# A change to a kernel

A Trainium2 kernel in Tile for eight cores. Each change is traced through the code before it is run; then its result is given, and at the end why.

## The inputs

From the reference program:

~~~python
kernel_name = 'mk_prb_d1_jaxref_r8_14e9fd'
_drawn_inputs = setup_float32
def setup_float32(seed: int=0):
    np.random.seed(seed)
    _w = jnp.asarray
    def _L0_attn_setup():
        import jax, jax.numpy as jnp
        import numpy as np
        B, T = (4, 256)
        D_MODEL = 128
        N_HEADS = 8
        HEAD_DIM = 32
        KV_LRANK = 64
        def _orthogonalize_per_head(w):
            chunks = w.reshape(N_HEADS, HEAD_DIM, D_MODEL)
            def ns(m):
                A = m @ m.T
                Bm = 1.5 * jnp.eye(HEAD_DIM, dtype=m.dtype) - 0.5 * A
                return Bm @ m
            return jax.vmap(ns)(chunks).reshape(w.shape)
        key = jax.random.key(0)
        ks = jax.random.split(key, 6)
        def lin(k, out_dim, in_dim):
            bound = 1.0 / np.sqrt(in_dim)
            return jax.random.uniform(k, (out_dim, in_dim), jnp.float32, -bound, bound)
        Wq = _orthogonalize_per_head(lin(ks[0], N_HEADS * HEAD_DIM, D_MODEL))
        return {'x': jax.random.normal(ks[1], (B, T, D_MODEL), jnp.float32), 'Wq': Wq, 'Wkv_down': lin(ks[2], KV_LRANK, D_MODEL), 'Wk_up': lin(ks[3], N_HEADS * HEAD_DIM, KV_LRANK), 'Wv_up': lin(ks[4], N_HEADS * HEAD_DIM, KV_LRANK), 'Wo': lin(ks[5], D_MODEL, N_HEADS * HEAD_DIM)}
    _L0_attn_in = _L0_attn_setup()
    def _L0_ffn_setup():
        import jax, jax.numpy as jnp
        import numpy as np
        TOP_K = 2
        key = jax.random.key(0)
        ks = jax.random.split(key, 5)
        B, T, D, F, E = (2, 256, 128, 512, 8)
        x = jax.random.normal(ks[0], (B, T, D), dtype=jnp.float32)
        router_w = jax.random.normal(ks[1], (D, E + 1), dtype=jnp.float32) * 0.02
        router_b = jax.random.normal(ks[2], (E + 1,), dtype=jnp.float32) * 0.02
        w1 = jax.random.normal(ks[3], (E, D, F), dtype=jnp.float32) * 0.02
        w2 = jax.random.normal(ks[4], (E, F, D), dtype=jnp.float32) * 0.02
        return {'x': x, 'router_w': router_w, 'router_b': router_b, 'w1': w1, 'w2': w2}
    _L0_ffn_in = _L0_ffn_setup()
    _d = {'L0_attn_x': _L0_attn_in['x'], 'L0_attn_Wq': _L0_attn_in['Wq'], 'L0_attn_Wkv_down': _L0_attn_in['Wkv_down'], 'L0_attn_Wk_up': _L0_attn_in['Wk_up'], 'L0_attn_Wv_up': _L0_attn_in['Wv_up'], 'L0_attn_Wo': _L0_attn_in['Wo'], 'L0_ffn_router_w': _L0_ffn_in['router_w'], 'L0_ffn_router_b': _L0_ffn_in['router_b'], 'L0_ffn_w1': _L0_ffn_in['w1'], 'L0_ffn_w2': _L0_ffn_in['w2']}
    _x0 = _d['L0_attn_x']
    _d['L0_attn_x'] = jax.random.normal(jax.random.fold_in(jax.random.key(0), 1), (4, 1024, 128), dtype=_x0.dtype)
    del _x0
    return _d
def setup_float32(seed=0):
    import zlib
    import numpy as np
    out = dict(_drawn_inputs(seed))
    spreads = {}
    factors = {'L0_attn_Wq': 7.567,
     'L0_attn_Wkv_down': 7.632,
     'L0_attn_Wk_up': 7.562,
     'L0_attn_Wv_up': 6.046,
     'L0_attn_Wo': 6.062,
     'L0_ffn_router_b': 36.296,
     'L0_ffn_w1': 45.68,
     'L0_ffn_w2': 41.517,
     'L0_ffn_router_w': 8.0}
    for name, (base, spread) in spreads.items():
        noise = np.random.default_rng([zlib.crc32(name.encode()), seed]).standard_normal(out[name].shape)
        drawn = base * np.exp(spread * noise) if base else spread * noise
        out[name] = jnp.asarray(drawn.astype(out[name].dtype))
    for name, factor in factors.items():
        out[name] = (out[name] * factor).astype(out[name].dtype)
    return out
def setup_inputs():
    return {k: jnp.asarray(v).astype(jnp.bfloat16) for k, v in setup_float32(0).items()}
~~~

## The kernel

This version passes the check below. Lines that stand in the diff are not repeated here, as marked.

~~~python
from concourse import mybir
import concourse.bass as bass
from concourse.masks import make_identity
dt = mybir.dt
AF = mybir.ActivationFunctionType
ALU = mybir.AluOpType
AX = mybir.AxisListType
F32, BF, FH = dt.float32, dt.bfloat16, dt.float16
SCALE = 32 ** -0.5
# ... lines 10 to 15 stand in the diff
    x = ins["L0_attn_x"]
    PE, ACT, DVE, POOL, SP = nc.tensor, nc.scalar, nc.vector, nc.gpsimd, nc.sync
# ... lines 18 to 31 stand in the diff
        wku_r = sb.tile([128, 2, 64], BF, name="wku_r")
# ... lines 33 to 43 stand in the diff
        SP.dma_start(out=rb[:], in_=ins["L0_ffn_router_b"].rearrange("(a e) -> a e", a=1))
        w1 = sb.tile([128, 8, 512], BF, name="w1")
        w1v = ins["L0_ffn_w1"].rearrange("e d f -> d e f")
        for e in range(0, 8, 2):
            SP.dma_start(out=w1[:, e:e + 2, :], in_=w1v[:, e:e + 2])
        wo_r = sb.tile([128, 256], BF, name="wo_r")
        SP.dma_start(out=wo_r[:], in_=ins["L0_attn_Wo"][:, :])
        w2 = sb.tile([128, 8, 4, 128], BF, name="w2")
        w2v = ins["L0_ffn_w2"].rearrange("e (p c) d -> p e c d", c=4)
        SP.dma_start(out=w2[:, 0:4], in_=w2v[:, 0:4])
        SP.dma_start(out=w2[:, 4:8], in_=w2v[:, 4:8])
        with tc.manual_schedule(engines={mybir.EngineType.PE, mybir.EngineType.Activation, mybir.EngineType.DVE, mybir.EngineType.Pool}):
            wz = sb.tile([128, 512], BF, name="wz")
            DVE.memset(wz[:], 0.0)
            idb = sb.tile([128, 128], BF, name="idb")
            make_identity(nc, idb[:])
            ACT.preload_act_table_set("natural_log_exp_and_others")
            epsb = sb.tile([128, 1], F32, name="epsb")
            DVE.memset(epsb[:], 1e-5)
            ones = sb.tile([128, 128], BF, name="ones")
            POOL.memset(ones[:], 1.0)
            wqT = sb.tile([128, 4, 128], FH, name="wqT")
            DVE.memset(wqT[:], 0.0)
            wkT = sb.tile([128, 4, 128], FH, name="wkT")
            DVE.memset(wkT[:], 0.0)
            idh = sb.tile([128, 128], FH, name="idh")
            POOL.tensor_copy(idh[:], idb[:])
            kb = sb.tile([128, 1], F32, name="kb")
            POOL.memset(kb[:], 0.0)
            POOL.memset(kb[32:33, :], 1.0)
# ... lines 74 to 91 stand in the diff
            lv = sb.tile([128, 8], F32, name="lv")
            nmr = sb.tile([128, 8], F32, name="nmr")
            xn = sb.tile([128, 8, 128], FH, name="xn")
            xnT = sb.tile([128, 1024], FH, name="xnT")
            xq = xnT[:, 0:512]
            def stats(g):
                for n in range(4 * g, 4 * g + 4):
                    DVE.bn_stats(st[:, n, :], x_all[:, n, :])
            def aggr(g):
                for n in range(4 * g, 4 * g + 4):
                    DVE.bn_aggr(mv[:, n, :], st[:, n, :])
            def root(g):
                s_ = slice(4 * g, 4 * g + 4)
                ACT.activation(lv[:, s_], mv[:, s_, 1], AF.Ln, bias=epsb[:])
                ACT.activation(rstd[:, s_], lv[:, s_], AF.Exp, scale=-0.5)
            def xn_dve(n):
                DVE.tensor_scalar(xn[:, n, :], x_all[:, n, :], mv[:, n, 0:1], rstd[:, n:n + 1], ALU.subtract, ALU.mult)
            def xn_act(n):
                ACT.activation(xn[:, n, :], x_all[:, n, :], AF.Identity, bias=nmr[:, n:n + 1], scale=rstd[:, n:n + 1])
# ... lines 111 to 399 stand in the diff
        with tc.collective(replica_groups=[list(range(8))], shared_outs=[every[:]], sems=1) as cc:
            (recv,) = cc.sems
            cc.remote_dma_broadcast_einops(every[:], res[:].rearrange("p n d -> p (n d)"), remote_sem=recv, repeat="R p f -> S p R f")
            cc.wait_inc(recv, 16, acquire=[every[:]])
        SP.dma_start(out=out.rearrange("b (h p n) d -> p (b h) (n d)", h=2, p=128, n=4), in_=every[:])
~~~

## The check

Each version is built for the chip and then run in the instruction-level simulator with its race detector on. The run must end, and the outputs must be finite and agree with the reference within bounds. A version can fail by a data race, a semaphore race, a deadlock, NaN or inf, wrong values, a read of memory that it has not written, or a refusal by the build. The simulator fills memory that was never written with NaN and refuses most reads of bytes that still belong to an earlier tile. Tile gives a tile its slot at its first write; tiles of one tag take their slots in the order in which the code first writes them, while other ready work may be reordered; a deadlock over slots is found when the kernel is built.

## Change 1, to the kernel above

~~~diff
--- before.py
+++ after.py
@@ -10,6 +10,65 @@
 EULER = 2.718281828459045
 def input_shard_spec():
     return {"L0_attn_x": (("core_a", "core_b"), None, None)}
+class Hold:
+    def __init__(self, tag):
+        self.tag, self.slot = tag, None
+class Task:
+    def __init__(self, **kw):
+        self.__dict__.update(kw)
+        self.end = None
+class Sched:
+    CROSS, SAME, SWITCH, STEP = 0.2, 0.06, 0.11, 0.02
+    def __init__(self, slots):
+        self.free = {tag: [0.0] * n for tag, n in slots.items()}
+        self.tasks = []
+    def hold(self, tag):
+        return Hold(tag)
+    def add(self, eng, dur, fn, deps=(), prio=50, take=None, give=None, mode=0, after=0.0):
+        t = Task(eng=eng, dur=dur, fn=fn, deps=list(deps), prio=prio, take=take, give=give, mode=mode,
+                 after=after, idx=len(self.tasks))
+        self.tasks.append(t)
+        return t
+    def run(self):
+        todo = {}
+        for t in self.tasks:
+            todo.setdefault(t.eng, []).append(t)
+        for q in todo.values():
+            q.sort(key=lambda t: (t.prio, t.idx))
+        idle = {e: 0.0 for e in todo}
+        mode = 0
+        now = 0.0
+        left = len(self.tasks)
+        while left:
+            for e, q in todo.items():
+                if idle[e] > now:
+                    continue
+                for t in q:
+                    if t.after > now or any(
+                            d.end is None or d.end + (self.SAME if d.eng == e else self.CROSS) > now for d in t.deps):
+                        continue
+                    if t.take is not None:
+                        pool = self.free[t.take.tag]
+                        ok = [i for i, x in enumerate(pool) if x is not None and x <= now]
+                        if not ok:
+                            continue
+                        t.take.slot = min(ok, key=lambda i: pool[i])
+                        pool[t.take.slot] = None
+                    dur = t.dur
+                    if e == "PE":
+                        if t.mode != mode:
+                            dur += self.SWITCH
+                        mode = t.mode
+                    t.end = now + dur
+                    idle[e] = t.end
+                    if t.give is not None:
+                        self.free[t.give.tag][t.give.slot] = t.end + self.CROSS - 0.05
+                    t.fn()
+                    q.remove(t)
+                    left -= 1
+                    break
+            now += self.STEP
+            assert now < 500, [t.__dict__ for q in todo.values() for t in q][:3]
 def kernel(tc, ins, outs):
     nc = tc.nc
     out = outs[0]
@@ -18,14 +77,15 @@
     pid = nc.partition_id()
     half = pid % 2
     with tc.tile_pool(name="sb", bufs=1) as sb, \
-         tc.tile_pool(name="pp", bufs=16) as pp, \
-         tc.tile_pool(name="psE", bufs=2, space=bass.MemoryType.PSUM) as psE, \
-         tc.tile_pool(name="psS", bufs=3, space=bass.MemoryType.PSUM) as psS, \
-         tc.tile_pool(name="one", bufs=1, space=bass.MemoryType.PSUM) as one:
-        def pE(shape, dtype, name):
-            return psE.tile(shape, dtype, name=name, tag="E")
-        def pS(shape, dtype, name):
-            return psS.tile(shape, dtype, name=name, tag="S")
+         tc.tile_pool(name="pp", bufs=20) as pp, \
+         tc.tile_pool(name="ps", bufs=1, space=bass.MemoryType.PSUM) as ps:
+        slots = {"S": [ps.tile([128, 512], F32, name=f"S{i}") for i in range(3)],
+                 "E": [ps.tile([128, 1024], F32, name=f"E{i}") for i in range(2)]}
+        acc = ps.tile([128, 4, 128], F32, name="acc")
+        def view(tag, i, dtype, width, rows=128):
+            n = width // 2 if dtype in (BF, FH) else width
+            ap = slots[tag][i][0:rows, 0:n]
+            return ap.bitcast(dtype) if dtype in (BF, FH) else ap
         xv = x[0].rearrange("(h p n) d -> h p n d", h=2, p=128, n=4)
         x_all = sb.tile([128, 8, 128], BF, name="x_all")
         SP.dma_start(out=x_all[:, 0:4, :], in_=xv[bass.ds(half, 1)].rearrange("h p n d -> p (h n) d"))
@@ -33,11 +93,11 @@
         ACT.dma_start(out=wku_r[:], in_=ins["L0_attn_Wk_up"].rearrange("(j p) d -> p j d", p=128))
         wvu_r = sb.tile([128, 2, 64], BF, name="wvu_r")
         ACT.dma_start(out=wvu_r[:], in_=ins["L0_attn_Wv_up"].rearrange("(j p) d -> p j d", p=128))
+        wkd = sb.tile([64, 128], BF, name="wkd")
+        ACT.dma_start(out=wkd[:], in_=ins["L0_attn_Wkv_down"][:, :])
+        wq_r = sb.tile([128, 2, 128], BF, name="wq_r")
+        ACT.dma_start(out=wq_r[:], in_=ins["L0_attn_Wq"].rearrange("(j p) d -> p j d", p=128))
         SP.dma_start(out=x_all[:, 4:8, :], in_=xv[bass.ds(1 - half, 1)].rearrange("h p n d -> p (h n) d"))
-        wkd = sb.tile([64, 128], BF, name="wkd")
-        SP.dma_start(out=wkd[:], in_=ins["L0_attn_Wkv_down"][:, :])
-        wq_r = sb.tile([128, 2, 128], BF, name="wq_r")
-        SP.dma_start(out=wq_r[:], in_=ins["L0_attn_Wq"].rearrange("(j p) d -> p j d", p=128))
         rw = sb.tile([128, 9], BF, name="rw")
         SP.dma_start(out=rw[:], in_=ins["L0_ffn_router_w"][:, :])
         rb = sb.tile([1, 9], BF, name="rb")
@@ -74,18 +134,22 @@
             POOL.memset(kb[96:97, :], 1.0)
             iot = sb.tile([128, 9], F32, name="iot")
             POOL.iota(iot[:], [[1, 9]], base=0, channel_multiplier=0, allow_small_or_imprecise_dtypes=True)
+            mhalf = sb.tile([128, 4], F32, name="mhalf")
+            POOL.memset(mhalf[:], -0.5)
             v = sb.tile([128, 8, 8, 33], FH, name="v")
             POOL.memset(v[:, :, :, 32:33], 1.0)
             nm = sb.tile([128, 4, 4, 128], FH, name="nm")
-            tw = pE([128, 1024], F32, "tw")
-            for i in range(9):
-                PE.matmul(tw[:, 0:512], wz[:, 0:128], wz[:], start=True, stop=True)
-            t1 = pS([64, 512], BF, "t1")
+            tw = slots["E"][1]
+            def warm(k):
+                for _ in range(k):
+                    PE.matmul(tw[:, 0:512], wz[:, 0:128], wz[:], start=True, stop=True)
+            warm(5)
+            t1 = view("S", 0, BF, 512, 64)
             for j in range(2):
                 PE.transpose(t1[:, j * 128:(j + 1) * 128], wku_r[:, j, :], idb[:])
                 PE.transpose(t1[:, 256 + j * 128:256 + (j + 1) * 128], wvu_r[:, j, :], idb[:])
             wkvT = sb.tile([64, 512], BF, name="wkvT")
-            ACT.copy(wkvT[:], t1[:])
+            ACT.copy(wkvT[:], t1)
             st = sb.tile([128, 8, 6], F32, name="st")
             mv = sb.tile([128, 8, 2], F32, name="mv")
             rstd = sb.tile([128, 8], F32, name="rstd")
@@ -111,289 +175,294 @@
             def mknmr(g):
                 s_ = slice(4 * g, 4 * g + 4)
                 DVE.scalar_tensor_tensor(nmr[:, s_], mv[:, s_, 0], -1.0, rstd[:, s_], ALU.mult, ALU.mult)
-            def xpose(g):
-                t3 = pS([128, 512], FH, "t3")
-                for n in range(4):
-                    PE.transpose(t3[:, n * 128:(n + 1) * 128], xn[:, g * 4 + n, :], idh[:])
-                DVE.tensor_copy(xnT[:, g * 512:(g + 1) * 512], t3[:])
             stats(0)
             aggr(0)
-            root(0)
-            t4 = pS([128, 512], BF, "t4")
+            warm(1)
+            t4 = view("S", 1, BF, 512)
             for n in range(4):
                 PE.transpose(t4[:, n * 128:(n + 1) * 128], x_all[:, n, :], idb[:])
             xrT = sb.tile([128, 512], BF, name="xrT")
-            DVE.tensor_copy(xrT[:], t4[:])
-            stats(1)
-            t0 = pE([128, 256], BF, "t0")
+            ACT.copy(xrT[:], t4)
+            root(0)
+            ACT.preload_act_table(AF.Gelu)
+            t2 = view("S", 2, F32, 512)
+            PE.matmul(t2, wkd[:], wkvT[:], start=True, stop=True)
+            t0 = view("E", 0, BF, 256)
             for j in range(2):
                 PE.transpose(t0[:, j * 128:(j + 1) * 128], wq_r[:, j, :], idb[:])
-            t2 = pS([128, 512], F32, "t2")
-            PE.matmul(t2[:], wkd[:], wkvT[:], start=True, stop=True)
-            t5 = pS([128, 6, 16], F32, "t5")
+            t5 = view("S", 0, F32, 96).rearrange("p (a b) -> p a b", a=6)
             for n in range(4):
                 PE.matmul(t5[:, n, 0:9], xrT[:, n * 128:(n + 1) * 128], rw[:], start=True, stop=True)
             PE.matmul(t5[:, 4, 0:9], ones[:], rw[:], start=True, stop=True)
             PE.matmul(t5[:, 5, 0:9], ones[0:1, :], rb[:], start=True, stop=True)
-            mknmr(0)
-            xn_act(1)
-            xn_dve(0)
-            xn_dve(2)
-            xn_dve(3)
-            ACT.activation(wqT[:].rearrange("d p (h w) -> d p h w", h=2)[:, :, :, 0:32],
-                           t0[:].rearrange("d (p h w) -> d p h w", p=4, h=2), AF.Copy, scale=SCALE)
-            ACT.copy(wkT[:].rearrange("d p (h w) -> d p h w", h=2)[:, :, :, 0:32],
-                     t2[:, 0:256].rearrange("d (p h w) -> d p h w", p=4, h=2))
+            warm(3)
+            DVE.tensor_scalar(wqT[:].rearrange("d p (h w) -> d p h w", h=2)[:, :, :, 0:32],
+                              t0.rearrange("d (p h w) -> d p h w", p=4, h=2), SCALE, None, ALU.mult)
+            DVE.tensor_copy(wkT[:].rearrange("d p (h w) -> d p h w", h=2)[:, :, :, 0:32],
+                            t2[:, 0:256].rearrange("d (p h w) -> d p h w", p=4, h=2))
             wvT = sb.tile([128, 256], FH, name="wvT")
-            aggr(1)
-            root(1)
             lg = sb.tile([128, 6, 9], F32, name="lg")
+            for n in range(4):
+                xn_dve(n)
             DVE.tensor_copy(lg[:], t5[:, :, 0:9])
-            xpose(0)
-            qT, kT, qA, Pt, avt = {}, {}, {}, {}, {}
+            DVE.bn_stats(st[:, 4, :], x_all[:, 4, :])
+            t3 = view("S", 1, FH, 512)
+            for n in range(4):
+                PE.transpose(t3[:, n * 128:(n + 1) * 128], xn[:, n, :], idh[:])
+            DVE.tensor_copy(xnT[:, 0:512], t3)
+            ACT.copy(wvT[:], t2[:, 256:512])
+            sched = Sched({"S": 3, "E": 2})
+            add = sched.add
+            b49 = [128, 4, 9]
+            lo, l1, l2, l3, u, ex, g1, g2, g, th_, den, num = [
+                sb.tile(b49, F32, name=q) for q in ("lo", "l1", "l2", "l3", "u", "ex", "g1", "g2", "g", "th_", "den", "num")]
+            m8 = sb.tile([128, 4, 8], F32, name="m8")
+            i8 = sb.tile([128, 4, 8], dt.uint32, name="i8")
+            i8f = sb.tile([128, 4, 2], F32, name="i8f")
+            zs = sb.tile([128, 4], F32, name="zs")
+            gb = sb.tile([128, 4, 8], BF, name="gb")
+            gT = sb.tile([8, 512], BF, name="gT")
+            G = sb.tile([128, 8, 512], BF, name="G")
             hT = sb.tile([128, 8, 4, 512], BF, name="hT")
             mx = sb.tile([128, 4, 2, 4, 2], F32, name="mx")
             woT = sb.tile([64, 4, 128], FH, name="woT")
-            G = sb.tile([128, 8, 512], BF, name="G")
-            def proj_q(p):
-                tq = pS([128, 512], F32, "tq")
-                PE.matmul(tq[:], wqT[:, p, :], xq, start=True, stop=True)
-                qT[p] = sb.tile([128, 512], FH, name=f"qT{p}")
-                DVE.tensor_copy(qT[p][:], tq[:])
-            def proj_k(p, c):
-                if c == 0:
-                    kT[p] = sb.tile([128, 1024], FH, name=f"kT{p}")
-                tk = pS([128, 512], F32, "tk")
-                PE.matmul(tk[:], wkT[:, p, :], xnT[:, c * 512:(c + 1) * 512], start=True, stop=True)
-                ACT.activation(kT[p][:, c * 512:(c + 1) * 512], tk[:], AF.Identity, bias=kb[:])
-            def proj_kk(p):
-                kT[p] = sb.tile([128, 1024], FH, name=f"kT{p}")
-                tk = pE([128, 1024], F32, "tk")
-                for c in range(2):
-                    PE.matmul(tk[:, c * 512:(c + 1) * 512], wkT[:, p, :], xnT[:, c * 512:(c + 1) * 512], start=True, stop=True)
-                ACT.activation(kT[p][:], tk[:], AF.Identity, bias=kb[:])
-            def proj_v(g):
-                tv = pE([128, 4, 256], F32, "tv")
+            qT = [sb.tile([128, 512], FH, name=f"qT{p}") for p in range(4)]
+            qA = [sb.tile([128, 512], FH, name=f"qA{p}") for p in range(4)]
+            kT = [sb.tile([128, 1024], FH, name=f"kT{p}") for p in range(4)]
+            gdram = nc.dram_tensor("gdram", [8, 512], BF)
+            def f():
+                POOL.tensor_tensor(l1[:], lg[:, 4:5, :].to_broadcast(b49), mv[:, 0:4, 0:1].to_broadcast(b49), ALU.mult)
+                POOL.tensor_tensor(l2[:], lg[:, 0:4, :], l1[:], ALU.subtract)
+                POOL.tensor_tensor(l3[:], l2[:], rstd[:, 0:4].unsqueeze(2).to_broadcast(b49), ALU.mult)
+                POOL.tensor_tensor(lo[:], l3[:], lg[:, 5:6, :].to_broadcast(b49), ALU.add)
+            r_lo = add("Pool", 0.8, f, prio=0)
+            def f():
                 for n in range(4):
-                    PE.matmul(tv[:, n, :], xnT[:, (4 * g + n) * 128:(4 * g + n + 1) * 128], wvT[:], start=True, stop=True)
-                ACT.copy(v[:, 4 * g:4 * g + 4, :, 0:32], tv[:].rearrange("k n (h w) -> k n h w", w=32))
-            def ffn1(e, c2):
-                th = pE([128, 2, 512], F32, "th")
-                for i in range(2):
-                    c = c2 * 2 + i
-                    PE.matmul(th[:, i, :], w1[:, e, :].rearrange("d (p c) -> d c p", c=4)[:, c, :], xq, start=True, stop=True)
-                ACT.activation(hT[:, e, 2 * c2:2 * c2 + 2, :], th[:], AF.Gelu)
-            def smax(p, n, c):
-                tS = [pS([128, 512], F32, "tS") for _ in range(2)]
-                for h in range(2):
-                    PE.matmul(tS[h][:], qT[p][64 * h:64 * h + 64, n * 128:(n + 1) * 128],
-                              kT[p][64 * h:64 * h + 64, c * 512:(c + 1) * 512], start=True, stop=True)
-                for h in range(2):
-                    DVE.tensor_reduce(mx[:, p, c, n, h:h + 1], tS[h][:], AX.X, ALU.max, negate=True)
-            def fin_max(p):
-                DVE.tensor_tensor(nm[:, p].rearrange("q n (a b) -> q n a b", a=2)[:, :, :, 32], mx[:, p, 0], mx[:, p, 1], ALU.min)
-                tm = pS([128, 512], F32, "tm")
-                PE.matmul(tm[:], wqT[:, p, :], xq, start=True, stop=False, skip_group_check=True)
+                    DVE.max(m8[:, n, :], lo[:, n, :])
+            r_mx = add("DVE", 0.31, f, [r_lo], prio=1)
+            r_u = add("Pool", 0.3, lambda: POOL.tensor_tensor(u[:], lo[:], m8[:, :, 0:1].to_broadcast(b49), ALU.subtract), [r_mx], prio=0)
+            r_th = add("ACT", 0.2, lambda: ACT.activation(th_[:], u[:], AF.Tanh, scale=0.5), [r_u], prio=0)
+            def f():
+                POOL.tensor_scalar(den[:], th_[:], -1.0, 1.0, ALU.mult, ALU.add)
+                POOL.tensor_scalar(num[:], th_[:], 1.0, None, ALU.add)
+            r_dn = add("Pool", 0.5, f, [r_th], prio=0)
+            r_rc = add("DVE", 0.3, lambda: DVE.reciprocal(den[:], den[:]), [r_dn], prio=1)
+            r_ex = add("Pool", 0.3, lambda: POOL.tensor_tensor(ex[:], num[:], den[:], ALU.mult), [r_rc], prio=0)
+            def f():
                 for n in range(4):
-                    PE.matmul(tm[:, n * 128:(n + 1) * 128], nm[:, p, n, :], idh[:], start=False, stop=True, skip_group_check=True)
-                qA[p] = sb.tile([128, 512], FH, name=f"qA{p}")
-                DVE.tensor_copy(qA[p][:], tm[:])
-            acc = one.tile([128, 4, 128], F32, name="acc")
+                    DVE.max_index(i8[:, n, :], m8[:, n, :], lo[:, n, :])
+                DVE.tensor_copy(i8f[:], i8[:, :, 0:2])
+            r_mi = add("DVE", 0.4, f, [r_mx], prio=2)
+            def f():
+                ib = iot[:].unsqueeze(1).to_broadcast(b49)
+                DVE.tensor_tensor(g1[:], ib, i8f[:, :, 0:1].to_broadcast(b49), ALU.is_equal)
+                DVE.tensor_tensor(g2[:], ib, i8f[:, :, 1:2].to_broadcast(b49), ALU.is_equal)
+            r_eq = add("DVE", 0.22, f, [r_mi], prio=2)
+            def f():
+                DVE.tensor_reduce(zs[:], ex[:], AX.X, ALU.add)
+                DVE.reciprocal(zs[:], zs[:])
+            r_zs = add("DVE", 0.26, f, [r_ex], prio=1)
+            def f():
+                POOL.tensor_tensor(g1[:], g1[:], g2[:], ALU.add)
+                POOL.tensor_tensor(g1[:], ex[:], g1[:], ALU.mult)
+                POOL.tensor_tensor(g[:], g1[:], zs[:].unsqueeze(2).to_broadcast(b49), ALU.mult)
+                POOL.tensor_copy(gb[:], g[:, :, 0:8])
+            r_g = add("Pool", 1.1, f, [r_eq, r_zs], prio=0)
+            nmset = add("Pool", 1.75, lambda: POOL.memset(nm[:], 0.0), [r_lo], prio=3)
+            h = sched.hold("S")
+            def f(h=h):
+                for n in range(4):
+                    PE.transpose(view("S", h.slot, BF, 512, 8)[:, n * 128:(n + 1) * 128], gb[:, n, :], idb[:])
+            r_gt = add("PE", 0.3, f, [r_g], prio=1, take=h)
+            def f(h=h):
+                DVE.tensor_copy(gT[:], view("S", h.slot, BF, 512, 8))
+                SP.dma_start(out=gdram[:, :], in_=gT[:])
+                for e in range(0, 8, 2):
+                    SP.dma_start(out=G[:, e:e + 2, :], in_=gdram[e:e + 2, :].flatten().rearrange("(a n) -> a n", a=1).to_broadcast([128, 1024]).rearrange("p (e t) -> p e t", e=2))
+            r_gv = add("DVE", 0.33, f, [r_gt], prio=1, give=h)
+            Gd = [add(f"DMA{i}", 4.4 + 0.8 * i, lambda: None, [r_gv]) for i in range(4)]
+            def f():
+                for n in range(5, 8):
+                    DVE.bn_stats(st[:, n, :], x_all[:, n, :])
+            o_st = add("DVE", 0.61, f, prio=4)
+            o_ag = add("DVE", 0.3, lambda: aggr(1), [o_st], prio=4)
+            def f():
+                POOL.tensor_scalar(lv[:, 4:8], mv[:, 4:8, 1], 1e-5, None, ALU.add)
+                POOL.tensor_tensor(rstd[:, 4:8], lv[:, 4:8], mhalf[:], ALU.pow)
+            o_rs = add("Pool", 1.3, f, [o_ag], prio=1)
+            o_xn = [add("DVE", 0.23, lambda n=n: xn_dve(n), [o_rs], prio=5) for n in range(4, 8)]
+            h = sched.hold("S")
+            def f(h=h):
+                for n in range(4):
+                    PE.transpose(view("S", h.slot, FH, 512)[:, n * 128:(n + 1) * 128], xn[:, 4 + n, :], idh[:])
+            o_tp = add("PE", 0.3, f, o_xn, prio=2, take=h)
+            o_xT = add("DVE", 0.33, lambda h=h: DVE.tensor_copy(xnT[:, 512:1024], view("S", h.slot, FH, 512)), [o_tp], prio=3, give=h)
+            def proj_half(p, c, deps, prio):
+                h = sched.hold("S")
+                a = add("PE", 0.263, lambda: PE.matmul(view("S", h.slot, F32, 512), wkT[:, p, :], xnT[:, c * 512:(c + 1) * 512], start=True, stop=True),
+                        deps, prio=prio, take=h)
+                return add("ACT", 0.58, lambda: ACT.activation(kT[p][:, c * 512:(c + 1) * 512], view("S", h.slot, F32, 512), AF.Identity, bias=kb[:]),
+                           [a], prio=prio, give=h)
+            def proj_k(p, deps, prio):
+                h = sched.hold("E")
+                def f():
+                    for c in range(2):
+                        PE.matmul(slots["E"][h.slot][:, c * 512:(c + 1) * 512], wkT[:, p, :], xnT[:, c * 512:(c + 1) * 512], start=True, stop=True)
+                a = add("PE", 0.53, f, deps, prio=prio, take=h)
+                return add("ACT", 1.0, lambda: ACT.activation(kT[p][:], slots["E"][h.slot][:], AF.Identity, bias=kb[:]), [a], prio=prio, give=h)
+            def proj_q(p, prio, eng, after=0.0):
+                h = sched.hold("S")
+                a = add("PE", 0.263, lambda: PE.matmul(view("S", h.slot, F32, 512), wqT[:, p, :], xq, start=True, stop=True), [], prio=prio, take=h, after=after)
+                if eng == "DVE":
+                    return add("DVE", 0.6, lambda: DVE.tensor_copy(qT[p][:], view("S", h.slot, F32, 512)), [a], prio=prio, give=h)
+                return add("ACT", 0.48, lambda: ACT.copy(qT[p][:], view("S", h.slot, F32, 512)), [a], prio=prio, give=h)
+            def proj_v(gr, deps, prio):
+                h = sched.hold("E")
+                def f():
+                    for n in range(4):
+                        PE.matmul(slots["E"][h.slot][:, n * 256:(n + 1) * 256], xnT[:, (4 * gr + n) * 128:(4 * gr + n + 1) * 128], wvT[:], start=True, stop=True)
+                a = add("PE", 0.53, f, deps, prio=prio, take=h)
+                return add("ACT", 0.91, lambda: ACT.copy(v[:, 4 * gr:4 * gr + 4, :, 0:32], slots["E"][h.slot][:].rearrange("k (n h w) -> k n h w", n=4, w=32)),
+                           [a], prio=prio, give=h)
+            k_ok = {(0, 0): proj_half(0, 0, [], 0)}
+            q_ok = {0: proj_q(0, 0, "DVE")}
+            k_ok[0, 1] = proj_half(0, 1, [o_xT], 3)
+            LANE = 100.0
+            for p, at in ((1, 5), (2, 11), (3, 17)):
+                q_ok[p] = proj_q(p, 5, "ACT", 3.0 + 3.0 * p)
+                k_ok[p, 0] = k_ok[p, 1] = proj_k(p, [o_xT], LANE + at - 0.3)
+            v_ok = [proj_v(gr, [o_xT], LANE + 13 + gr - 0.2) for gr in range(2)]
+            gate_ok = {}
+            g_last = None
+            for i in range(16):
+                e, c2 = divmod(i, 2)
+                h = sched.hold("E")
+                def f(e=e, c2=c2, h=h):
+                    for j in range(2):
+                        PE.matmul(slots["E"][h.slot][:, j * 512:(j + 1) * 512],
+                                  w1[:, e, :].rearrange("d (p c) -> d c p", c=4)[:, 2 * c2 + j, :], xq, start=True, stop=True)
+                a = add("PE", 0.53, f, [], prio=LANE + i, take=h)
+                g_last = add("ACT", 0.904, lambda e=e, c2=c2, h=h: ACT.activation(
+                    hT[:, e, 2 * c2:2 * c2 + 2, :], slots["E"][h.slot][:].rearrange("p (c t) -> p c t", c=2), AF.Gelu), [a], prio=LANE + i, give=h)
+                def f(e=e, c2=c2):
+                    POOL.tensor_tensor(hT[:, e, 2 * c2:2 * c2 + 2, :], hT[:, e, 2 * c2:2 * c2 + 2, :],
+                                       G[:, e, :].unsqueeze(1).to_broadcast([128, 2, 512]), ALU.mult)
+                gate_ok[i] = add("Pool", 2.12, f, [g_last, Gd[e // 2]], prio=10 + i)
             first = [True]
             def acc_mm(n, lhsT, rhs, stop=False):
                 PE.matmul(acc[:, n, :], lhsT, rhs, start=first[0], stop=stop, skip_group_check=True)
                 first[0] = False
-            def expu(p, kt):
-                tE = pE([128, 2, 512], F32, "tE")
-                for h in range(2):
-                    PE.matmul(tE[:, h, :], kT[p][64 * h:64 * h + 64, kt * 128:(kt + 1) * 128],
-                              qA[p][64 * h:64 * h + 64, :], start=True, stop=True)
-                P = pp.tile([128, 2, 512], BF, name="P")
-                ACT.activation(P[:], tE[:], AF.Exp)
-                Pt[p, kt] = P
-            def avmm(p, kt):
-                if kt == 0:
-                    avt[p] = pS([128, 4, 2, 33], F32, "av")
-                P = Pt[p, kt]
-                for n in range(4):
-                    for h in range(2):
-                        PE.matmul(avt[p][:, n, h, :], P[:, h, n * 128:(n + 1) * 128], v[:, kt, 2 * p + h, :],
-                                  start=(kt == 0 and n == 0 and h == 0), stop=(kt == 7), skip_group_check=True)
-            at_ = {}
-            def norm1(p):
-                a = avt[p]
-                R = sb.tile([128, 4, 2], F32, name=f"R{p}")
-                DVE.reciprocal(R[:], a[:, :, :, 32])
-                at = sb.tile([128, 4, 2, 32], FH, name=f"at{p}")
-                DVE.tensor_tensor(at[:], a[:, :, :, 0:32], R[:].unsqueeze(3).to_broadcast([128, 4, 2, 32]), ALU.mult)
-                at_[p] = at
-            def norm2(p):
-                tt = pS([64, 512], FH, "tt")
-                for n in range(4):
-                    PE.transpose(tt[:, n * 128:(n + 1) * 128], at_[p][:, n].rearrange("q h w -> q (h w)"), idh[:])
-                aT = sb.tile([64, 512], FH, name=f"aT{p}")
-                DVE.tensor_copy(aT[:], tt[:])
-                at_[p] = aT
-            def norm3(p):
-                for n in range(4):
-                    acc_mm(n, at_[p][:, n * 128:(n + 1) * 128], woT[:, p, :], stop=(p == 3))
-            def ffn2(i):
+            for i in range(32):
                 e, c = divmod(i, 4)
-                for n in range(4):
-                    acc_mm(n, hT[:, e, c, n * 128:(n + 1) * 128], w2[:, e, c, :])
-            proj_k(0, 0)
-            proj_q(0)
-            b49 = [128, 4, 9]
-            T49 = lambda nm_: sb.tile(b49, F32, name=nm_)
-            lo, l1, l2, l3, u, ex, g1, g2, g = [T49(q) for q in ("lo", "l1", "l2", "l3", "u", "ex", "g1", "g2", "g")]
-            POOL.tensor_tensor(l1[:], lg[:, 4:5, :].to_broadcast(b49), mv[:, 0:4, 0:1].to_broadcast(b49), ALU.mult)
-            POOL.tensor_tensor(l2[:], lg[:, 0:4, :], l1[:], ALU.subtract)
-            POOL.tensor_tensor(l3[:], l2[:], rstd[:, 0:4].unsqueeze(2).to_broadcast(b49), ALU.mult)
-            POOL.tensor_tensor(lo[:], l3[:], lg[:, 5:6, :].to_broadcast(b49), ALU.add)
-            m8 = sb.tile([128, 4, 8], F32, name="m8")
-            i8 = sb.tile([128, 4, 8], dt.uint32, name="i8")
-            i8f = sb.tile([128, 4, 2], F32, name="i8f")
-            zs = sb.tile([128, 4], F32, name="zs")
-            for n in range(4):
-                DVE.max(m8[:, n, :], lo[:, n, :])
-            POOL.tensor_tensor(u[:], lo[:], m8[:, :, 0:1].to_broadcast(b49), ALU.subtract)
-            ACT.activation(ex[:], u[:], AF.Exp)
-            ACT.preload_act_table(AF.Gelu)
-            for n in range(4):
-                DVE.max_index(i8[:, n, :], m8[:, n, :], lo[:, n, :])
-            xn_dve(4)
-            xn_dve(5)
-            xn_dve(6)
-            xn_dve(7)
-            smax(0, 0, 0)
-            xpose(1)
-            proj_k(0, 1)
-            ffn1(0, 0)
-            DVE.tensor_copy(i8f[:], i8[:, :, 0:2])
-            ib = iot[:].unsqueeze(1).to_broadcast(b49)
-            DVE.tensor_reduce(zs[:], ex[:], AX.X, ALU.add)
-            DVE.tensor_tensor(g1[:], ib, i8f[:, :, 0:1].to_broadcast(b49), ALU.is_equal)
-            DVE.tensor_tensor(g2[:], ib, i8f[:, :, 1:2].to_broadcast(b49), ALU.is_equal)
-            DVE.reciprocal(zs[:], zs[:])
-            POOL.tensor_tensor(g1[:], g1[:], g2[:], ALU.add)
-            POOL.tensor_tensor(g1[:], ex[:], g1[:], ALU.mult)
-            POOL.tensor_tensor(g[:], g1[:], zs[:].unsqueeze(2).to_broadcast(b49), ALU.mult)
-            gb = sb.tile([128, 4, 8], BF, name="gb")
-            POOL.tensor_copy(gb[:], g[:, :, 0:8])
-            POOL.memset(nm[:, 0], 0.0)
-            POOL.memset(nm[:, 1:4], 0.0)
-            smax(0, 1, 0)
-            ACT.copy(wvT[:], t2[:, 256:512])
-            def gates():
-                t6 = pS([8, 512], BF, "t6")
-                for n in range(4):
-                    PE.transpose(t6[:, n * 128:(n + 1) * 128], gb[:, n, :], idb[:])
-                gT = sb.tile([8, 512], BF, name="gT")
-                DVE.tensor_copy(gT[:], t6[:])
-                gdram = nc.dram_tensor("gdram", [8, 512], BF)
-                SP.dma_start(out=gdram[:, :], in_=gT[:])
-                SP.dma_start(out=G[:], in_=gdram[:, :].flatten().rearrange("(a n) -> a n", a=1).to_broadcast([128, 4096]).rearrange("p (e t) -> p e t", e=8))
-            def wout():
-                t7 = pS([64, 512], BF, "t7")
+                def f(e=e, c=c):
+                    for n in range(4):
+                        acc_mm(n, hT[:, e, c, n * 128:(n + 1) * 128], w2[:, e, c, :])
+                add("PE", 0.27, f, [gate_ok[2 * e + c // 2]], prio=5000 + i)
+            h = sched.hold("S")
+            def f(h=h):
                 for p in range(4):
-                    PE.transpose(t7[:, p * 128:(p + 1) * 128], wo_r[:, 64 * p:64 * p + 64], idb[:])
-                DVE.tensor_copy(woT[:].rearrange("a p d -> a (p d)"), t7[:])
-            alane = [("g", e, c2) for e in range(8) for c2 in range(2)][1:] + [("x", p, kt) for p in range(4) for kt in range(8)]
-            alane.insert(2, ("k", 1))
-            alane.insert(7, ("k", 2))
-            alane.insert(10, ("v", 0))
-            alane.insert(12, ("v", 1))
-            alane.insert(16, ("k", 3))
-            dlane = [(0, n, 0) for n in range(2, 4)] + [(0, n, 1) for n in range(4)]
-            for p in range(1, 4):
-                dlane += [(p, n, c) for n in range(4) for c in range(2)]
-            tA, tD = 0.0, 0.0
-            ai, di = 0, 0
-            gated = set()
-            av_todo = []
-            f2 = 0
-            gq = []
-            gates_done = False
-            def flush_gates():
-                while gq and gates_done:
-                    e = gq.pop(0)
-                    for c2 in range(2):
-                        POOL.tensor_tensor(hT[:, e, 2 * c2:2 * c2 + 2, :], hT[:, e, 2 * c2:2 * c2 + 2, :],
-                                           G[:, e, :].unsqueeze(1).to_broadcast([128, 2, 512]), ALU.mult)
-            sdone = {0: 2, 1: 0, 2: 0, 3: 0}
-            fin = {}
-            def filler():
-                nonlocal f2, tD
-                if av_todo:
-                    av_todo.pop(0)()
-            while ai < len(alane) or di < len(dlane):
-                flush_gates()
-                can_a = ai < len(alane)
-                if can_a and alane[ai][0] == "x" and alane[ai][1] not in fin:
-                    can_a = False
-                if can_a and alane[ai][0] == "x":
-                    tA = max(tA, fin[alane[ai][1]] + 1.0)
-                if can_a and (tA <= tD or di >= len(dlane)):
-                    it = alane[ai]
-                    ai += 1
-                    if it[0] == "g":
-                        ffn1(it[1], it[2])
-                        tA += 0.93
-                        if it[2] == 1:
-                            gq.append(it[1])
-                    elif it[0] == "k":
-                        proj_kk(it[1])
-                        tA += 1.0
-                    elif it[0] == "v":
-                        proj_v(it[1])
-                        tA += 0.95
+                    PE.transpose(view("S", h.slot, BF, 512, 64)[:, p * 128:(p + 1) * 128], wo_r[:, 64 * p:64 * p + 64], idb[:])
+            w_t = add("PE", 0.3, f, [], prio=5, take=h, after=14.0)
+            w_ok = add("ACT", 0.48, lambda h=h: ACT.copy(woT[:].rearrange("a p d -> a (p d)"), view("S", h.slot, BF, 512, 64)), [w_t], prio=90, give=h)
+            lane = 0
+            groups = [(p, tuple(range(4))) for p in range(3)] + [(3, (0, 1)), (3, (2, 3))]
+            res_deps = {}
+            sidx = 0
+            xi = 0
+            for p, ns in groups:
+                w = 128 * len(ns)
+                lo_t = 128 * ns[0]
+                tag = f"{p}_{ns[0]}"
+                reds = []
+                order = [(n, c) for c in range(2) for n in ns] if p == 0 else [(n, c) for n in ns for c in range(2)]
+                for n, c in order:
+                    for hd in range(2):
+                        h = sched.hold("S")
+                        def f(p=p, n=n, c=c, hd=hd, h=h):
+                            PE.matmul(view("S", h.slot, F32, 512), qT[p][64 * hd:64 * hd + 64, n * 128:(n + 1) * 128],
+                                      kT[p][64 * hd:64 * hd + 64, c * 512:(c + 1) * 512], start=True, stop=True)
+                        a = add("PE", 0.2, f, [q_ok[p], k_ok[p, c]], prio=10 + 0.01 * sidx, take=h, mode=1)
+                        def f(p=p, n=n, c=c, hd=hd, h=h):
+                            DVE.tensor_reduce(mx[:, p, c, n, hd:hd + 1], view("S", h.slot, F32, 512), AX.X, ALU.max, negate=True)
+                        reds.append(add("DVE", 0.598, f, [a], prio=10 + 0.01 * sidx, give=h))
+                        sidx += 1
+                def f(p=p, ns=ns):
+                    s_ = slice(ns[0], ns[-1] + 1)
+                    DVE.tensor_tensor(nm[:, p].rearrange("q n (a b) -> q n a b", a=2)[:, s_, :, 32], mx[:, p, 0, s_], mx[:, p, 1, s_], ALU.min)
+                fa = add("DVE", 0.08, f, reds + [nmset], prio=0)
+                h = sched.hold("S")
+                def f(p=p, ns=ns, h=h, w=w):
+                    for j, n in enumerate(ns):
+                        PE.transpose(view("S", h.slot, FH, w)[:, j * 128:(j + 1) * 128], nm[:, p, n, :], idh[:])
+                fb = add("PE", 0.07 * len(ns), f, [fa], prio=0, take=h)
+                def f(p=p, h=h, w=w, lo_t=lo_t):
+                    DVE.tensor_tensor(qA[p][:, lo_t:lo_t + w], view("S", h.slot, FH, w), qT[p][:, lo_t:lo_t + w], ALU.add)
+                fc = add("DVE", 0.09 + 0.06 * len(ns), f, [fb], prio=0, give=h)
+                kpu = 4 // len(ns)
+                xs, Ps = [], []
+                for kt in range(0, 8, kpu):
+                    h = sched.hold("E")
+                    def f(p=p, kt=kt, h=h, kpu=kpu, lo_t=lo_t, w=w):
+                        for j in range(kpu):
+                            for hd in range(2):
+                                PE.matmul(slots["E"][h.slot][:, hd * 512 + j * w:hd * 512 + (j + 1) * w],
+                                          kT[p][64 * hd:64 * hd + 64, (kt + j) * 128:(kt + j + 1) * 128],
+                                          qA[p][64 * hd:64 * hd + 64, lo_t:lo_t + w], start=True, stop=True)
+                    a = add("PE", 0.3, f, [fc, k_ok[p, 1]], prio=LANE + 20 + xi, take=h, mode=1)
+                    P = sb.tile([128, 2, kpu, w], BF, name=f"P{tag}_{kt}") if False else None
+                    cell = {}
+                    def f(h=h, kpu=kpu, w=w, cell=cell):
+                        cell["P"] = pp.tile([128, 2, 512], BF, name="P")
+                        ACT.activation(cell["P"][:], slots["E"][h.slot][:].rearrange("k (h t) -> k h t", h=2), AF.Exp)
+                    x_ = add("ACT", 0.904 + (1.3 if xi == 0 else 0), f, [a, g_last], prio=LANE + 20 + xi, give=h)
+                    xs.append(x_)
+                    Ps.append(cell)
+                    xi += 1
+                hv = sched.hold("S")
+                prev = None
+                nu = len(xs)
+                for i in range(nu):
+                    def f(p=p, i=i, kpu=kpu, ns=ns, hv=hv, Ps=Ps, nu=nu, w=w):
+                        av = view("S", hv.slot, F32, len(ns) * 66).rearrange("q (n h w) -> q n h w", n=len(ns), h=2)
+                        P = Ps[i]["P"]
+                        for j in range(kpu):
+                            for m in range(len(ns)):
+                                for hd in range(2):
+                                    PE.matmul(av[:, m, hd, :], P[:, hd, j * w + m * 128:j * w + (m + 1) * 128], v[:, i * kpu + j, 2 * p + hd, :],
+                                              start=(i == 0 and j == 0 and m == 0 and hd == 0), stop=(i == nu - 1 and j == kpu - 1), skip_group_check=True)
+                    deps = [xs[i], v_ok[0], v_ok[1]]
+                    if i == 0:
+                        deps.append(xs[nu - 3] if p < 3 else xs[0])
                     else:
-                        _, p, kt = it
-                        expu(p, kt)
-                        tA += 0.93
-                        if p == 3:
-                            if kt > 0:
-                                avmm(p, kt - 1)
-                        elif kt == 7:
-                            av_todo += [lambda p=p, i=i: (avmm(p, 2 * i), avmm(p, 2 * i + 1)) for i in range(4)]
-                            av_todo += [lambda p=p: norm1(p), lambda p=p: norm2(p), lambda p=p: norm3(p)]
-                        if f2 < 32 and (p > 0 or kt > 3):
-                            ffn2(f2)
-                            f2 += 1
-                        filler()
+                        deps.append(prev)
+                    prev = add("PE", 0.21, f, deps, prio=5 if i == 0 else 50, take=hv if i == 0 else None)
+                R = sb.tile([128, len(ns), 2], F32, name=f"R{tag}")
+                at = sb.tile([128, len(ns), 2, 32], FH, name=f"at{tag}")
+                aT = sb.tile([64, w], FH, name=f"aT{tag}")
+                def f(ns=ns, hv=hv, R=R, at=at):
+                    av = view("S", hv.slot, F32, len(ns) * 66).rearrange("q (n h w) -> q n h w", n=len(ns), h=2)
+                    DVE.reciprocal(R[:], av[:, :, :, 32])
+                    DVE.tensor_tensor(at[:], av[:, :, :, 0:32], R[:].unsqueeze(3).to_broadcast([128, len(ns), 2, 32]), ALU.mult)
+                n1 = add("DVE", 0.55, f, [prev], prio=3, give=hv)
+                h = sched.hold("S")
+                def f(ns=ns, h=h, w=w, at=at):
+                    for j in range(len(ns)):
+                        PE.transpose(view("S", h.slot, FH, w, 64)[:, j * 128:(j + 1) * 128], at[:, j].rearrange("q h w -> q (h w)"), idh[:])
+                n2 = add("PE", 0.3, f, [n1], prio=4, take=h)
+                if p < 3:
+                    n3 = add("ACT", 0.48, lambda h=h, w=w, aT=aT: ACT.copy(aT[:], view("S", h.slot, FH, w, 64)), [n2], prio=3, give=h)
                 else:
-                    p, n, c = dlane[di]
-                    if p not in qT:
-                        proj_q(p)
-                        tD += 0.6
-                    smax(p, n, c)
-                    tD += 1.2
-                    di += 1
-                    sdone[p] += 1
-                    if sdone[p] == 8:
-                        fin_max(p)
-                        tD += 0.8
-                        fin[p] = tD
-                    if di == 1:
-                        gates()
-                        gates_done = True
-                        tD += 0.4
-                    if di == 6:
-                        wout()
-                        tD += 0.4
-                    filler()
-            while av_todo:
-                filler()
-            while f2 < 32:
-                ffn2(f2)
-                f2 += 1
-            avmm(3, 7)
-            norm1(3)
-            norm2(3)
-            norm3(3)
+                    n3 = add("DVE", 0.33, lambda h=h, w=w, aT=aT: DVE.tensor_copy(aT[:], view("S", h.slot, FH, w, 64)), [n2], prio=3, give=h)
+                def f(p=p, ns=ns, aT=aT):
+                    for j, n in enumerate(ns):
+                        acc_mm(n, aT[:, j * 128:(j + 1) * 128], woT[:, p, :], stop=(p == 3))
+                res_deps[p, ns] = add("PE", 0.3, f, [n3, w_ok], prio=60)
             base = sb.tile([128, 4, 128], F32, name="base")
-            POOL.tensor_tensor(base[:], xn[:, 0:4], g[:, :, 8:9].to_broadcast([128, 4, 128]), ALU.mult)
-            POOL.tensor_tensor(base[:], base[:], x_all[:, 0:4], ALU.add)
+            def f():
+                POOL.tensor_tensor(base[:], xn[:, 0:4], g[:, :, 8:9].to_broadcast([128, 4, 128]), ALU.mult)
+                POOL.tensor_tensor(base[:], base[:], x_all[:, 0:4], ALU.add)
+            add("Pool", 2.2, f, [r_g], prio=1000)
+            sched.run()
             res = sb.tile([128, 4, 128], BF, name="res")
             DVE.tensor_tensor(res[:], acc[:], base[:], ALU.add)
         every = sb.tile([128, 8, 512], BF, name="every")
~~~

### Trace

1. Inventory of the diff, in order.
   - A Python class `Sched` that simulates time and calls each task's `fn()` when it starts.
   - `pp` goes from 16 to 20 buffers. PSUM becomes fixed tiles `S0..S2`, `E0..E1`, `acc`, with `view` bitcasting them.
   - `wkd` and `wq_r` loads move to the ACT queue.
   - `mhalf` is added; warm-ups become `warm(k)`.
   - t1, t4, t2, t0, t5 and t3 become views. `wqT`/`wkT` copies move to DVE, `wvT` moves up, and a Gelu preload follows `root(0)`.
   - The gate's exp becomes tanh algebra; `rstd` for group 1 becomes a Pool `pow`; G is loaded by four DMAs.
   - The max row is transposed and added to `qT` instead of accumulated. Head pair 3 is split into two half groups. From the creation of `Sched` to `sched.run()`, all emission goes through tasks.

2. PSUM space. Three `[128, 512]` F32 tiles take 3 banks, two `[128, 1024]` take 4, and `acc` (4 x 128 x 4 = 2048 B) takes 1. That is 8 of 8 banks of 2 KiB. SBUF grows by 4 P buffers of 2 KiB plus small tiles. The large items (hT 32 KiB, P 40, w1, w2, G, kT, every at 8 each) stay well below 208 KiB.

3. Does every read follow its write in program order? The order is that of the `fn()` calls, and a dependent starts only after `d.end`. Gate chain: `r_lo` reads `lg`, `mv`, `rstd`, all emitted earlier. Then r_mx, r_u, r_th, r_dn, r_rc and r_ex are chained; `r_zs` has r_ex, `r_eq` has r_mi, and `r_g` has both. `gb` is written in r_g before r_gt. `G` is issued inside r_gv, and gate i waits on `Gd[e // 2]`. The order holds.

4. Gate mathematics. With t = tanh(u/2), (1+t)/(1-t) = e^u. u <= 0, so den = 1 - t lies in [1, 2]: no division by zero. At u = 0, ex is 1. For very negative u, num cancels towards 0, a small absolute error only.

5. Group 1 normalisation. `bn_stats` of n = 4 is emitted early, 5 to 7 in o_st, then aggr(1), then `lv = var + 1e-5`, then `pow` with -0.5 from `mhalf`, shapes `[128, 4]`. The base is positive, so no NaN. All operands are SBUF, which Pool may touch. Whether the build takes `ALU.pow` in a Pool tensor_tensor the Trainium skill does not say; nothing printed speaks against it. `o_xn` waits on o_rs, o_tp on all four, o_xT on o_tp.

6. Late-bound closures. Tasks made in loops use defaults (`h=h`, `p=p`, `cell=cell`); `proj_half`, `proj_k`, `proj_q` and `proj_v` capture their own locals. `at` is first an int in a loop, then rebound to a tile and passed as `at=at`. Tiles `lo`, `g`, `u`, `ex` are not rebound, since the slice start is called `lo_t`.

7. Slot reuse in the lists. Before the schedule, S0 holds t1 then t5, S1 t4 then t3, S2 t2, E0 t0, E1 the warm-ups. All readers (`wkvT`, `xrT`, `lg`, `xnT`, `wkT`, `wvT`, `wqT`) are emitted before `Sched` starts. Inside, `pool[slot] = None` until `give`, and the giver's `fn` is emitted before a later taker. Tile then orders writer after reader on the same tile.

8. Can DVE and ACT read one bank together? `wkT` on DVE reads `t2[:, 0:256]` while ACT reads `t2[:, 256:512]`: one bank, disjoint columns. The Trainium skill's PSUM page makes even read against read a collision. Both views come from tile S2, however, and Tile serialises any same-bank pair of two engines within a tensor. The same rule covers a PE transpose into low columns against that ACT read.

9. Scores and max. Task (p, n, c, hd) writes its own S slot, so row tiles 0 and 64 do not share a bank at once. `fa` waits on all reds plus `nmset`, so the memset precedes columns 32 and 96. `fb` transposes them into rows 32 and 96; `fc` adds `qT`, whose rows there are zero because wqT was zeroed. kT rows 32 and 96 are 1 through `kb`. The exponent is q·k - max as before. `fc` has one PSUM input and one SBUF input: legal on DVE.

10. Exponentials. p = 0: kpu = 1, w = 512, columns hd*512 to +512. Pair 3, ns (2, 3): w = 256, lo_t = 256, kpu = 2, kt = 0, 2, 4, 6; columns hd*512 + j*256, reaching 1024 at the last. Each bank receives one row tile. The AV task reads `P[:, hd, j*w + m*128...]` with `v[:, i*kpu + j]`, last index 3*2+1 = 7. Layouts agree.

11. AV accumulation. View width is 4*66 = 264, or 132. `start` is true only on the first matmul, which clears the bank's bits; other columns overwrite first and then add. The slot is held from i = 0 to n1, so no other start enters it. `v_ok` is in the deps of every AV task, which covers `v`. Its ones column comes from the early memset.

12. `acc`. `first[0]` is evaluated when `fn()` runs, so the first emitted matmul is the one that starts. Columns n = 0..3 share the bank and later ones overwrite on clear bits. A `stop` from pair 3 before some FFN matmuls has no effect on the bits. `res` is emitted after `sched.run()`.

13. P slots. There are 3*8 + 4 + 4 = 32 P tiles over 20 buffers, and `Sched` does not model them. Does exp 20 (p = 2, kt = 4) come before the AV matmul of P0? AV of p = 0 becomes ready after exp 5 and `v_ok`; its first task has priority 5, the rest 50, against 120+xi for exp matmuls. Its eight tasks take about 2.2 us with gaps of 0.06, while exps 6 to 20 need over 13 us. For p = 1, P8 to P11 are released after exp 13, before exps 28 to 31. No wait points forward.

14. Can the lists starve inside `Sched`? hv is held only while waiting for exps whose `fc` is done; exps use E slots. Other S holders are released by DVE or ACT without needing another S slot. Three simultaneous hv holders would still finish. The assert at 500 is far off.

15. DRAM and residual. `gdram` is written once and read by four DMAs in rows e:e+2, shape 1024 viewed as (2, 512), matching `G[:, e:e + 2, :]`; the write-to-read edge is the same kind as the one before. `base` waits on r_g and reads only finished tiles. Transposes keep dtype (BF into BF views, FH into FH).

16. Weighing. No fault was found on the printed lines. The riskiest new accesses are the shared-bank reads of S2, closed by Tile's bank tracking within one tensor, and P reuse, closed by the AV priorities 5 and 50 against `LANE + 20 + xi`. What remains open is acceptance of `pow` on Pool and of `bitcast` views. The forecast is that the version passes.

Verdict before the run: it passes the check (chance of passing: 82 in 100).

### Result

The version passed the check.

## Why change 1 passed

A near version deadlocked:

~~~text
concourse.bass_interp.DeadlockException: Deadlock detected!
Tile P_705 (needed by I-706, InstActivation from kernel.py::416) is waiting for a slot of tag 'P' (without tag= or offset=, a tile's tag is its name) of pool 'pp' (bufs=16); all of that tag's slots are held by P_500, P_541, P_550, P_563, P_574, P_586, P_594, P_606, P_617, P_625, P_637, P_647, P_661, P_672, P_685, P_692.
If the tiles on a line above must be live at the same time, raise bufs= for their tag or give some of them another tag.
Core 0, ins I-719, InstActivation from kernel.py::416 deadlocked waiting for instruction I-706, InstActivation from kernel.py::416 to start in instruction I-719
[cut]
~~~

From that version to this one:

~~~diff
--- before.py
+++ after.py
@@ -78,5 +78,5 @@
     half = pid % 2
     with tc.tile_pool(name="sb", bufs=1) as sb, \
-         tc.tile_pool(name="pp", bufs=16) as pp, \
+         tc.tile_pool(name="pp", bufs=20) as pp, \
          tc.tile_pool(name="ps", bufs=1, space=bass.MemoryType.PSUM) as ps:
         slots = {"S": [ps.tile([128, 512], F32, name=f"S{i}") for i in range(3)],
@@ -311,7 +311,7 @@
                 a = add("PE", 0.53, f, deps, prio=prio, take=h)
                 return add("ACT", 1.0, lambda: ACT.activation(kT[p][:], slots["E"][h.slot][:], AF.Identity, bias=kb[:]), [a], prio=prio, give=h)
-            def proj_q(p, prio, eng):
+            def proj_q(p, prio, eng, after=0.0):
                 h = sched.hold("S")
-                a = add("PE", 0.263, lambda: PE.matmul(view("S", h.slot, F32, 512), wqT[:, p, :], xq, start=True, stop=True), [], prio=prio, take=h)
+                a = add("PE", 0.263, lambda: PE.matmul(view("S", h.slot, F32, 512), wqT[:, p, :], xq, start=True, stop=True), [], prio=prio, take=h, after=after)
                 if eng == "DVE":
                     return add("DVE", 0.6, lambda: DVE.tensor_copy(qT[p][:], view("S", h.slot, F32, 512)), [a], prio=prio, give=h)
@@ -330,5 +330,5 @@
             LANE = 100.0
             for p, at in ((1, 5), (2, 11), (3, 17)):
-                q_ok[p] = proj_q(p, LANE + at - 0.4, "ACT")
+                q_ok[p] = proj_q(p, 5, "ACT", 3.0 + 3.0 * p)
                 k_ok[p, 0] = k_ok[p, 1] = proj_k(p, [o_xT], LANE + at - 0.3)
             v_ok = [proj_v(gr, [o_xT], LANE + 13 + gr - 0.2) for gr in range(2)]
@@ -363,5 +363,5 @@
                 for p in range(4):
                     PE.transpose(view("S", h.slot, BF, 512, 64)[:, p * 128:(p + 1) * 128], wo_r[:, 64 * p:64 * p + 64], idb[:])
-            w_t = add("PE", 0.3, f, [], prio=900, take=h, after=12.0)
+            w_t = add("PE", 0.3, f, [], prio=5, take=h, after=14.0)
             w_ok = add("ACT", 0.48, lambda h=h: ACT.copy(woT[:].rearrange("a p d -> a (p d)"), view("S", h.slot, BF, 512, 64)), [w_t], prio=90, give=h)
             lane = 0
@@ -436,5 +436,5 @@
                     else:
                         deps.append(prev)
-                    prev = add("PE", 0.21, f, deps, prio=50, take=hv if i == 0 else None)
+                    prev = add("PE", 0.21, f, deps, prio=5 if i == 0 else 50, take=hv if i == 0 else None)
                 R = sb.tile([128, len(ns), 2], F32, name=f"R{tag}")
                 at = sb.tile([128, len(ns), 2, 32], FH, name=f"at{tag}")
@@ -449,5 +449,5 @@
                     for j in range(len(ns)):
                         PE.transpose(view("S", h.slot, FH, w, 64)[:, j * 128:(j + 1) * 128], at[:, j].rearrange("q h w -> q (h w)"), idh[:])
-                n2 = add("PE", 0.3, f, [n1], prio=20, take=h)
+                n2 = add("PE", 0.3, f, [n1], prio=4, take=h)
                 if p < 3:
                     n3 = add("ACT", 0.48, lambda h=h, w=w, aT=aT: ACT.copy(aT[:], view("S", h.slot, FH, w, 64)), [n2], prio=3, give=h)
~~~

The place where it could most easily have broken is the reuse of `P` slots. Every exponential writes a fresh `pp.tile([128, 2, 512], BF, name="P")`, 32 in all, while `Sched` models only the slots "S" and "E". A `P` slot comes free only when the AV matmuls that read it have run. If `Sched` emits more exponentials than `bufs` before the AV task of the oldest `P`, the new tile waits on ACT for a slot whose reader on PE is emitted later, and that is a deadlock if PE's manual order holds the reader behind work that waits for that exponential or for ACT work behind it.

The near version did that. With `bufs=16`, its message shows a further `P` waiting while sixteen are held. There the AV tasks all had `prio=50`, behind score matmuls at `10 + 0.01 * sidx`, and the first must also take an "S" slot that those scores compete for. Likely this starved the first AV task.

Here `prio=5 if i == 0 else 50` lets it take its slot ahead of the scores, and `bufs=20` adds four tiles of slack. The moved `proj_q`, `w_t` and `n2` priorities also change who takes "S". Which edit alone would suffice is not run. The rule, that a slot returns only after its tile's readers, comes from the message together with the code.

On a chip. No chip run of this version is shown, and a pass in the simulator leaves that open.

The trace in hindsight. Step 13 decided it: it saw that `Sched` does not model `P` and tested reuse. Its margin is partly wrong. "priority 5, the rest 50, against 120+xi for exp matmuls" is true but leaves out the nearer rival: the score matmuls have priority `10 + 0.01 * sidx`, ahead of 50, and compete with the later AV tasks for PE; only the first AV task takes an "S" slot. Step 16 repeats the omission when it calls `P` reuse closed by the same comparison. "AV of p = 0 becomes ready after exp 5" is not the whole of it: the first task's deps are `xs[0]`, `v_ok` and `xs[nu - 3]`, exp 5, but the later ones also wait for their own exp, up to exp 7. So its 2.2 us, eight times 0.21 plus gaps of 0.06, is only a lower bound. Step 14's "Three simultaneous hv holders would still finish" holds inside `Sched`: the AV tasks after the first take no "S" slot and wait only for exps, which use "E", so `n1` is reached and gives the slot back. The pass settles the doubts about `pow` and `bitcast` for the build.

To carry over. Where a hand-written scheduler fixes the emission order but leaves one tile pool out of its model, count the tiles emitted before the oldest one's last reader, with every rival for that reader's engine and slots included, and compare it with `bufs`.
